# A change to a kernel

A Trainium2 kernel in Tile. Each change is traced through the code before it is run; then its result is given, and at the end why.

## The inputs

From the reference program:

~~~python
kernel_name = 'mk_decoder_postln_d4_seqx_r8_6f4fea'
~~~

The reference program's inputs, by name, type and shape:

~~~text
x: float32 [16, 128, 256]
ctx_2048: float32 [16, 128, 256]
mask_BxSxS2_ff0: float32 [16, 128, 128]
L0_attn_Wq: float32 [256, 2048]
L0_attn_Wk: float32 [256, 2048]
L0_attn_Wv: float32 [256, 2048]
L0_attn_Wa: float32 [256, 16]
L0_attn_ba: float32 [16]
L0_attn_Wb: float32 [256, 16]
L0_attn_bb: float32 [16]
L0_attn_Wg: float32 [256, 2048]
L0_attn_Wo: float32 [2048, 256]
L0_attn_qconv_w: float32 [2048, 1, 4]
L0_attn_qconv_b: float32 [2048]
L0_attn_kconv_w: float32 [2048, 1, 4]
L0_attn_kconv_b: float32 [2048]
L0_attn_vconv_w: float32 [2048, 1, 4]
L0_attn_vconv_b: float32 [2048]
L0_attn_ln_g: float32 [128]
L0_attn_ln_b: float32 [128]
L0_xattn_Wq: float32 [256, 256]
L0_xattn_bq: float32 [256]
L0_xattn_Wk: float32 [256, 256]
L0_xattn_bk: float32 [256]
L0_xattn_Wv: float32 [256, 256]
L0_xattn_bv: float32 [256]
L0_ffn_ln_gamma: float32 [256]
L0_ffn_ln_beta: float32 [256]
L0_ffn_spline_bases: float32 [64, 4, 16]
L0_ffn_spline_slopes: float32 [64, 4, 16]
L0_ffn_output_scale: float32 [64]
L1_attn_W_Q: float32 [16, 256, 16]
L1_attn_W_K: float32 [16, 256, 16]
L1_attn_W_V: float32 [16, 256, 16]
L1_attn_W_G: float32 [256, 256]
L1_attn_W_O: float32 [256, 256]
L1_attn_gn_weight: float32 [256]
L1_attn_gn_bias: float32 [256]
L1_xattn_wq: float32 [256, 256]
L1_xattn_bq: float32 [256]
L1_xattn_wkv: float32 [512, 256]
L1_xattn_bkv: float32 [512]
L1_xattn_wp: float32 [256, 256]
L1_xattn_bp: float32 [256]
L1_ffn_wq_gate: int32 [704, 256]
L1_ffn_s_gate: float32 [704]
L1_ffn_wq_up: int32 [704, 256]
L1_ffn_s_up: float32 [704]
L1_ffn_wq_down: int32 [256, 704]
L1_ffn_s_down: float32 [256]
L2_attn_w_q_down: float32 [192, 256]
L2_attn_q_norm_w: float32 [192]
L2_attn_w_q_up: float32 [3072, 192]
L2_attn_w_kv_down: float32 [128, 256]
L2_attn_kv_norm_w: float32 [64]
L2_attn_w_kv_up: float32 [4096, 64]
L2_attn_w_o: float32 [256, 2048]
L2_ffn_W_g: float32 [1024, 256]
L2_ffn_W_u: float32 [1024, 256]
L2_ffn_W_d: float32 [256, 1024]
L3_attn_W_in: float32 [8512, 256]
L3_attn_conv_w: float32 [4352, 1, 4]
L3_attn_conv_b: float32 [4352]
L3_attn_dt_bias: float32 [64]
L3_attn_A_log: float32 [64]
L3_attn_D_param: float32 [64]
L3_attn_norm_w: float32 [4096]
L3_attn_W_out: float32 [256, 4096]
L3_xattn_gamma: float32 []
L3_ffn_W1: float32 [1024, 256]
L3_ffn_B1: float32 [1024]
L3_ffn_W2: float32 [256, 1024]
L3_ffn_B2: float32 [256]
~~~

## The kernel

This version passes the check below. Parts that the changes do not touch are left out, as marked.

~~~python
import math
from contextlib import ExitStack
import numpy as np
import concourse.bacc as bacc
import concourse.bass as bass
import concourse.tile as tile
from concourse import bass_isa, mybir
from concourse.bass_utils import run_bass_kernel_spmd
F32 = mybir.dt.float32
BF16 = mybir.dt.bfloat16
I32 = mybir.dt.int32
AF = mybir.ActivationFunctionType
ALU = mybir.AluOpType
AX = mybir.AxisListType
PSUM = bass.MemoryType.PSUM
NB = 16
S = 128
D = 256
NG = 4
MAGIC = 12582912.0
BIG = 1.0e30
NSTAGES = 12
class Packer:
    def __init__(self):
        self.at, self.parts, self.n = {}, [], 0
    def add(self, name, a):
        self.at[name] = (self.n, self.n + a.shape[-1])
        self.n += a.shape[-1]
        self.parts.append(a)
    def array(self):
        return np.ascontiguousarray(np.concatenate(self.parts, axis=-1))
def _per_partition(a, width=128):
    a = np.asarray(a)
    n = a.shape[0]
    chunks = -(-n // width)
    if chunks * width != n:
        pad = np.zeros((chunks * width - n,) + a.shape[1:], a.dtype)
        a = np.concatenate([a, pad], axis=0)
    a = a.reshape((chunks, width) + a.shape[1:])
    a = np.moveaxis(a, 1, 0)
    return a.reshape(width, -1)
def _constants():
    f = np.float32
    p = np.arange(128)[:, None]
    t = np.arange(128)[None, :]
    c = {}
    c["ident"] = (p == t).astype(f)
    c["tri_le"] = (p <= t).astype(f)
    c["tri_gt"] = (p > t).astype(f)
    c["tri_s"] = (p <= t).astype(f) / f(128.0)
    lv = [((p >> l) % 2 == 0) & ((t >> l) == (p >> l) + 1) for l in range(7)]
    c["levels"] = np.concatenate([m.astype(f) for m in lv], axis=1)
    c["neg_causal"] = np.where(t > p, f(-(2.0**100)), f(0.0)).astype(f)
    par = (np.arange(128) // 16) % 2
    c["parity"] = np.stack([par == 0, par == 1], axis=1).astype(f)
    c["cidx"] = np.broadcast_to(np.arange(7, -1, -1, dtype=f), (128, 8))
    c["tidx"] = np.broadcast_to(np.arange(63, -1, -1, dtype=f), (128, 64))
    c["iota17"] = np.broadcast_to(np.arange(17, dtype=f), (128, 17))
    c["neghalf"] = np.full((128, 4), -0.5, f)
    gam = (1.0 - np.exp(np.linspace(np.log(1.0 / 32), np.log(1.0 / 64), 16))).astype(f)
    dm = (t - p)[None].astype(np.float64)
    dec = np.where(dm >= 0, gam.astype(np.float64)[:, None, None] ** np.maximum(dm, 0), 0.0)
    dec = dec.reshape(4, 4, 128, 128).transpose(2, 1, 0, 3)
    c["ret_decay"] = dec.reshape(128, 2048).astype(f)
    xscale = (np.arange(0, 16, 2, dtype=f) + f(6.4)) / f(22.4)
    pos = np.arange(128, dtype=f)
    scale = (xscale.astype(np.float64)[None, :] ** (pos[:, None].astype(np.float64) / 64)).astype(f)
    inv = (1.0 / 10000.0 ** (np.arange(8, dtype=np.float64) / 8)).astype(f)
    ang = (pos[:, None] * inv[None, :]).astype(f).astype(np.float64)
    sgn = np.tile(np.array([-1.0, 1.0]), 8)[None, :]
    def terms(sc):
        return (
            np.repeat(np.cos(ang) * sc, 2, axis=1).T,
            (np.repeat(np.sin(ang) * sc, 2, axis=1) * sgn).T,
        )
    cq, sq = terms(scale.astype(np.float64))
    ck, sk = terms(1.0 / scale.astype(np.float64))
    c["xpos_q"] = np.tile(np.concatenate([cq, sq], axis=0), (4, 1)).astype(f)
    c["xpos_kc"] = np.tile(ck, (8, 1)).astype(f)
    c["xpos_ks"] = np.tile(sk, (8, 1)).astype(f)
    inv = (1.0 / 500000.0 ** (np.arange(0, 64, 2, dtype=np.float64) / 64)).astype(f)
    ang = (pos[:, None] * inv[None, :]).astype(f).astype(np.float64)
    sgn = np.tile(np.array([-1.0, 1.0]), 32)[None, :]
    co = np.repeat(np.cos(ang), 2, axis=1)
    si = np.repeat(np.sin(ang), 2, axis=1) * sgn
    c["rope_cT"] = np.tile(co.T, (2, 1)).astype(f)
    c["rope_sT"] = np.tile(si.T, (2, 1)).astype(f)
    c["rope_c"] = co.astype(f)
    c["rope_s"] = si.astype(f)
    return c
def _swap(a, axis):
    n = a.shape[axis]
    return np.take(a, np.arange(n) ^ 1, axis=axis)
def _layout(i):
    i = {k: np.asarray(v) for k, v in i.items()}
    cat = np.concatenate
    d = {}
    d["x"] = i["x"]
    d["ctx"] = i["ctx_2048"]
    d["ctxT"] = i["ctx_2048"].reshape(NB * S, D).T
    d["mask"] = i["mask_BxSxS2_ff0"]
    rows, cols, consts = Packer(), Packer(), Packer()
    def row(name, a):
        rows.add(name, np.asarray(a).reshape(-1))
    def col(name, a, width=128):
        cols.add(name, _per_partition(a, width))
    w = np.stack([i["L0_attn_W" + n].reshape(D, 16, 128) for n in "kqvg"], axis=2)
    d["s0_w"] = w.reshape(D, 16 * 512)
    d["s0_wab"] = cat([i["L0_attn_Wa"], i["L0_attn_Wb"]], axis=1)
    d["s0_wo"] = i["L0_attn_Wo"]
    row("s0_bab", cat([i["L0_attn_ba"], i["L0_attn_bb"]]))
    for n in "kqv":
        col("s0_cw" + n, i[f"L0_attn_{n}conv_w"][:, 0, :])
# ... lines 114 to 119 left out
    col("s1_bk", i["L0_xattn_bk"])
    row("s1_bv", i["L0_xattn_bv"])
    row("s2_g", i["L0_ffn_ln_gamma"])
    row("s2_b", i["L0_ffn_ln_beta"])
# ... lines 124 to 132 left out
    def heads(wt, second):
        both = cat([wt, second], axis=2)
        return both.transpose(1, 0, 2).reshape(D, 512)
    wq, wk = i["L1_attn_W_Q"], i["L1_attn_W_K"]
# ... lines 137 to 182 left out
    col("s9_nw", i["L3_attn_norm_w"])
    row("s9_dtb", i["L3_attn_dt_bias"])
    row("s9_al", i["L3_attn_A_log"])
    row("s10_gamma", i["L3_xattn_gamma"])
    d["s11_w1"] = i["L3_ffn_W1"].T
    d["s11_w2"] = i["L3_ffn_W2"].T
    row("s11_b1", i["L3_ffn_B1"])
    row("s11_b2", i["L3_ffn_B2"])
    for k, v in _constants().items():
        consts.add(k, v)
    d["rows"] = rows.array().reshape(1, -1)
    d["cols"] = cols.array()
    d["consts"] = consts.array()
    d = {k: np.ascontiguousarray(v) for k, v in d.items()}
    return d, {"rows": rows.at, "cols": cols.at, "consts": consts.at}
def bc(ap, *shape):
    return ap.to_broadcast(list(shape))
class Decoder:
    def __init__(self, ctx, nc, tc, aps, out, at, stages):
        self.nc, self.tc, self.a, self.out, self.at = nc, tc, aps, out, at
        self.stages = stages
        self.base = ctx.enter_context(tc.tile_pool(name="base", bufs=1))
        self.small = ctx.enter_context(tc.tile_pool(name="small", bufs=4))
        self.psA = ctx.enter_context(tc.tile_pool(name="psA", bufs=5, space=PSUM))
        self.psB = ctx.enter_context(tc.tile_pool(name="psB", bufs=3, space=PSUM))
        self.setup()
    def ps(self, *shape, dtype=F32):
        return self._bank(self.psA, "A", shape, dtype)
    def pt(self, *shape, dtype=F32):
        return self._bank(self.psB, "B", shape, dtype)
    def _bank(self, pool, tag, shape, dtype):
        n = 512 if dtype == F32 else 1024
        t = pool.tile([128, n], dtype, tag=tag, name="bank" + tag)
        used = math.prod(shape)
        t = t[:, :used]
        if len(shape) > 1:
            names = "abcd"[: len(shape)]
            lhs = " ".join(names)
            t = t.rearrange(
                f"p ({lhs}) -> p {lhs}", **{n: s for n, s in zip(names, shape)}
            )
        return t
    def sm(self, *shape, tag, bufs=None):
        return self.small.tile([128, *shape], F32, tag=tag, name=tag, bufs=bufs)
    def row(self, name):
        lo, hi = self.at["rows"][name]
        return self.rows[:, lo:hi]
    def col(self, name):
        lo, hi = self.at["cols"][name]
        return self.cols[:, lo:hi]
    def const(self, pool, name, engine=None):
        lo, hi = self.at["consts"][name]
        t = pool.tile([128, hi - lo], F32, tag="c_" + name, name="c_" + name)
        (engine or self.nc.sync).dma_start(t, self.a["consts"][:, lo:hi])
        return t
    def setup(self):
        nc, base = self.nc, self.base
        self.ident = self.const(base, "ident")
        self.X = base.tile([128, NB, D], F32, name="X")
# ... lines 242 to 244 left out
        self.xT = base.tile([128, 2, NB * S], F32, name="xT")
        n = self.a["rows"].shape[1]
        self.rows = base.tile([128, n], F32, name="rows")
        nc.gpsimd.dma_start(self.rows, self.a["rows"].to_broadcast([128, n]))
        n = self.a["cols"].shape[1]
        self.cols = base.tile([128, n], F32, name="cols")
        nc.scalar.dma_start(self.cols, self.a["cols"])
        self.neghalf = self.const(base, "neghalf", nc.scalar)
        self.parity = self.const(base, "parity", nc.scalar)
        self.identb = base.tile([128, 128], BF16, name="identb")
        nc.vector.tensor_copy(self.identb, self.ident)
        self.ones = base.tile([128, 1], F32, name="ones")
        nc.vector.memset(self.ones, 1.0)
    def rsqrt(self, out, var, eps, n, scale=None):
        nc = self.nc
        ve = self.sm(4, tag="rs_ve")[:, :n]
        if scale is None:
            nc.gpsimd.tensor_scalar(ve, var, eps, None, ALU.add)
        else:
            nc.gpsimd.tensor_scalar(ve, var, scale, eps, ALU.mult, ALU.add)
        nc.gpsimd.tensor_tensor(out, ve, self.neghalf[:, :n], ALU.pow)
    def moments(self, srcs, eps, tag):
        nc = self.nc
        n = len(srcs)
        mv = self.sm(4, 2, tag=tag + "_mv")
        for j, s in enumerate(srcs):
            st = self.sm(6, tag=tag + "_st", bufs=8)
            nc.vector.bn_stats(st, s)
            nc.vector.bn_aggr(mv[:, j, :], st)
        rstd = self.sm(4, tag=tag + "_rs")
        self.rsqrt(rstd[:, :n], mv[:, :n, 1], eps, n)
        return mv, rstd
    def load_transposed(self, g):
        nc = self.nc
        for half in range(2):
# ... lines 280 to 288 left out
            )
    def finish(self, g, last=False):
        nc = self.nc
        bs = range(4 * g, 4 * g + 4)
        mv, rstd = self.moments([self.X[:, b, :] for b in bs], 1e-5, "ln")
        for j, b in enumerate(bs):
            nc.vector.tensor_scalar(
                self.X[:, b, :], self.X[:, b, :], mv[:, j, 0:1], rstd[:, j : j + 1],
                ALU.subtract, ALU.mult,
            )
        if last:
            nc.sync.dma_start(
                self.out.rearrange("b s d -> s b d")[:, 4 * g : 4 * g + 4, :],
                self.X[:, 4 * g : 4 * g + 4, :],
            )
        else:
            self.load_transposed(g)
    def xTs(self, k, b, n=1):
        return self.xT[:, k, b * S : (b + n) * S]
    def mm(self, out, lhsT, rhs, k=0, n=1):
        self.nc.tensor.matmul(out, lhsT=lhsT, rhs=rhs, start=(k == 0), stop=(k == n - 1))
    def run(self):
# ... lines 311 to 316 left out
        def open_weights(n):
            cm = tc.tile_pool(name=f"w{n}", bufs=1, side=sides[n % 2])
            pool = cm.__enter__()
            weights[n] = (cm, getattr(self, f"w{n}")(pool))
        open_weights(names[0])
        for j, n in enumerate(names):
# ... lines 323 to 325 left out
            with tc.tile_pool(name=f"k{n}", bufs=2, side=sides[n % 2]) as wk:
                getattr(self, f"s{n}")(wk, w, n == names[-1])
            cm.__exit__(None, None, None)
    def w0(self, pool):
        nc = self.nc
        w = {}
        w["tri_le"] = self.const(pool, "tri_le", nc.scalar)
        w["tri_gt"] = self.const(pool, "tri_gt", nc.scalar)
        w["tri_s"] = self.const(pool, "tri_s", nc.scalar)
        w["levels"] = self.const(pool, "levels", nc.scalar)
        w["wab"] = pool.tile([128, 2, 32], F32, name="wab")
        nc.sync.dma_start(w["wab"], self.a["s0_wab"].rearrange("(k p) c -> p k c", p=128))
        return w
    def conv_silu(self, wk, dst, p, cw, cb, tag):
        nc = self.nc
        acc = wk.tile([128, 4, 128], F32, tag=tag + "_acc", name="acc")
        nc.scalar.activation(acc, p, AF.Identity, scale=cw[:, 3:4], bias=cb)
        for s in (1, 2, 3):
            nc.vector.scalar_tensor_tensor(
                acc[:, :, s:], p[:, :, : S - s], cw[:, 3 - s : 4 - s], acc[:, :, s:],
                ALU.mult, ALU.add,
            )
        th = wk.tile([128, 4, 128], F32, tag=tag + "_th", name="th")
        nc.scalar.activation(th, acc, AF.Tanh)
        nc.vector.scalar_tensor_tensor(dst, th, 1.0, acc, ALU.add, ALU.mult)
    def s0(self, wk, w, last):
        nc = self.nc
        one = wk.tile([128, 3 * 64 + 3 * 16 + 2], F32, name="half_cols", bufs=1)
        lo = self.at["cols"]["s0_cwk"][0]
# ... lines 355 to 359 left out
        z = wk.tile([128, NB, 32], F32, name="zab", bufs=1)
        la = wk.tile([128, NB, 16], F32, name="la", bufs=1)
        be = wk.tile([128, NB, 16], F32, name="be", bufs=1)
# ... lines 363 to 372 left out
        tmp = wk.tile([128, NB, 16], F32, name="la_tmp", bufs=1)
        nc.vector.scalar_tensor_tensor(tmp, za, -1.0, za, ALU.mult, ALU.min)
        nc.scalar.activation(tmp, tmp, AF.Exp)
        nc.scalar.activation(tmp, tmp, AF.Ln, bias=1.0)
        nc.vector.scalar_tensor_tensor(la, za, 0.0, tmp, ALU.min, ALU.subtract)
        levels = w["levels"].rearrange("p (l t) -> p l t", l=7)
        for hp in range(8):
            wh = wk.tile([128, 2, 1024], F32, tag="wh", name="wh")
# ... lines 381 to 384 left out
            wo = wk.tile([128, 2, D], F32, tag="wo", name="wo")
# ... lines 386 to 408 left out
    def s0_unit(self, wk, w, levels, g, h, wh, cw, cb, lng, lnb, la, be):
        nc = self.nc
        def t4(tag, bufs=None):
            return wk.tile([128, 4, 128], F32, tag=tag, name=tag, bufs=bufs)
        kq = wk.tile([128, 2, 4, 128], F32, tag="kq", name="kq")
# ... lines 414 to 423 left out
        nc.scalar.activation(gT, p, AF.Tanh, scale=0.5)
# ... lines 425 to 460 left out
        def level(l):
            t = t4("lv", bufs=3)
            nc.gpsimd.tensor_tensor(t, mT, bc(levels[:, l : l + 1, :], 128, 4, 128), ALU.mult)
            return t
# ... lines 465 to 511 left out
        on = t4("on")
# ... lines 513 to 520 left out
        nc.scalar.activation(oT, p, AF.Identity, scale=lng, bias=lnb)
        nc.vector.scalar_tensor_tensor(oT, gT, 1.0, oT, ALU.add, ALU.mult)
        return oT
    def w1(self, pool):
        w = pool.tile([128, 2, 768], F32, name="w1")
        self.nc.sync.dma_start(w, self.a["s1_w"].rearrange("(k p) c -> p k c", p=128))
        return w
    def s1(self, wk, w, last):
        nc = self.nc
        for g in range(NG):
            mask = wk.tile([128, 4, 128], F32, tag="mask", name="mask")
# ... lines 532 to 534 left out
            qk = wk.tile([128, 2, 2, 4, 128], F32, tag="qk", name="qk")
# ... lines 536 to 546 left out
            v = wk.tile([128, 4, D], F32, tag="v1", name="v1")
# ... lines 548 to 560 left out
            sc = wk.tile([128, 4, 128], F32, tag="sc", name="sc")
# ... lines 562 to 573 left out
            scT = wk.tile([128, 4, 128], F32, tag="scT", name="scT")
# ... lines 575 to 586 left out
    def w2(self, pool):
        nc = self.nc
        w = {n: self.const(pool, n, nc.scalar) for n in ("cidx", "tidx", "iota17")}
        w["sl"] = pool.tile([128, 2, 16], F32, name="sl2")
        nc.sync.dma_start(w["sl"], self.a["s2_sl"].rearrange("(c p) g -> p c g", p=128))
        w["tbl"] = pool.tile([64, 132], F32, name="tbl2")
        nc.sync.dma_start(w["tbl"][:, :129], self.a["s2_tbl"])
        return w
    def s2(self, wk, w, last):
        nc = self.nc
        one = dict(bufs=1)
        ss = wk.tile([128, 2], F32, name="ss2", **one)
# ... lines 599 to 603 left out
        slope = wk.tile([128, D], F32, name="slope2", **one)
        nc.vector.tensor_copy(slope, p.rearrange("p c t -> p (c t)"))
        oh_all = wk.tile([128, NB, 64], F32, name="oh2", **one)
        xs_all = wk.tile([128, NB, 4], F32, name="xs2", **one)
        run = wk.tile([128, 2, 64], F32, name="run2", **one)
# ... lines 609 to 611 left out
        for g in range(NG):
            bs = range(4 * g, 4 * g + 4)
            xf = wk.tile([128, 4, D], F32, tag="xf2", name="xf2")
# ... lines 615 to 622 left out
            sg = wk.tile([128, 4, D], F32, tag="sg2", name="sg2")
            nc.scalar.activation(sg, xf, AF.Sign)
            nc.gpsimd.tensor_tensor(sg, sg, bc(slope.unsqueeze(1), 128, 4, D), ALU.mult)
            ts = wk.tile([128, 4, 64], F32, tag="ts2", name="ts2")
# ... lines 627 to 630 left out
            cs = wk.tile([128, 4, 8], F32, tag="cs2", name="cs2")
# ... lines 632 to 663 left out
            away = wk.tile([128, 4, 64], F32, tag="away2", name="away2")
            nc.vector.tensor_scalar(away, oh, -BIG, BIG, ALU.mult, ALU.add)
            for e, (red, comb) in enumerate(((ALU.min, ALU.add), (ALU.max, ALU.subtract))):
                ext = self.sm(4, tag="ext2")
                nc.vector.tensor_reduce(ext, xs, AX.X, red)
                cand = wk.tile([128, 4, 64], F32, tag="cand2", name="cand2")
                nc.vector.tensor_tensor(cand, oh, bc(ext.unsqueeze(2), 128, 4, 64), ALU.mult)
                nc.vector.tensor_tensor(cand, cand, away, comb)
                m = wk.tile([128, 64], F32, tag="m2", name="m2")
# ... lines 673 to 680 left out
        for g in range(NG):
# ... lines 682 to 686 left out
            ohT = wk.tile([64, 4, 128], F32, tag="ohT2", name="ohT2")
            nc.scalar.copy(ohT, p[:64])
            gt = wk.tile([128, 4, 131], F32, tag="gt2", name="gt2")
# ... lines 690 to 704 left out
            ge = wk.tile([128, 16, 17], F32, tag="ge2", name="ge2")
# ... lines 706 to 711 left out
            ohg = wk.tile([128, 16, 16], F32, tag="ohg2", name="ohg2")
            nc.vector.tensor_tensor(ohg, ge[:, :, :16], ge[:, :, 1:], ALU.subtract)
            sel = []
            for e in range(2):
                pr = wk.tile([128, 4, 64], F32, tag="pr2", name="pr2")
# ... lines 717 to 728 left out
            full = wk.tile([128, 4, D], F32, tag="xf2", name="full2")
# ... lines 730 to 738 left out
    def w3(self, pool):
        nc = self.nc
        w = {n: self.const(pool, n, nc.scalar) for n in ("xpos_q", "xpos_kc", "xpos_ks", "ret_decay")}
        w["wqk"] = pool.tile([128, 2, 1536], F32, name="wqk3")
        nc.sync.dma_start(w["wqk"], self.a["s3_wqk"].rearrange("(k p) c -> p k c", p=128))
        w["wvg"] = pool.tile([128, 2, 512], F32, name="wvg3")
        nc.sync.dma_start(w["wvg"], self.a["s3_wvg"].rearrange("(k p) c -> p k c", p=128))
        w["wo"] = pool.tile([128, 2, D], F32, name="wo3")
        nc.sync.dma_start(w["wo"], self.a["s3_wo"].rearrange("(k p) c -> p k c", p=128))
        return w
    def s3(self, wk, w, last):
        nc = self.nc
        dec = w["ret_decay"].rearrange("p (i c t) -> p i c t", i=4, c=4)
        for g in range(NG):
            q = wk.tile([128, 4, 4, 128], F32, tag="q3", name="q3")
            kk = wk.tile([128, 4, 4, 128], F32, tag="k3", name="k3")
            for c in range(4):
# ... lines 756 to 762 left out
                def tab(n):
                    return bc(w[n].unsqueeze(1), 128, 4, 128)
                nc.vector.tensor_tensor(q[:, c], ps[0], tab("xpos_q"), ALU.mult)
                t = wk.tile([128, 4, 128], F32, tag="t3", name="t3")
# ... lines 767 to 769 left out
            for j in range(4):
# ... lines 771 to 774 left out
                v = wk.tile([128, D], F32, tag="v3", name="v3")
                nc.scalar.copy(v, p[:, :D])
                gate = wk.tile([128, D], F32, tag="gate3", name="gate3")
# ... lines 778 to 783 left out
                ret = wk.tile([128, 4, 4, 128], F32, tag="ret3", name="ret3")
# ... lines 785 to 794 left out
                yc = wk.tile([128, 16, 16], F32, tag="yc3", name="yc3")
                nc.vector.tensor_tensor(yc, y, bc(mean.unsqueeze(2), 128, 16, 16), ALU.subtract)
                sq = wk.tile([128, 16, 16], F32, tag="sq3", name="sq3")
# ... lines 798 to 811 left out
    def project(self, wk, y, wo, b, tag, bias=None):
# ... lines 813 to 816 left out
        yT = wk.tile([128, 2, 128], F32, tag="yT" + tag, name="yT")
# ... lines 818 to 827 left out
        rs = self.sm(4, tag="qr" + tag)[:, :n]
        nc.vector.tensor_reduce(s, src, AX.X, ALU.max, apply_absolute_value=True)
# ... lines 830 to 838 left out
    def w4(self, pool):
        nc = self.nc
        w = {}
        for n in ("wq", "wp"):
            w[n] = pool.tile([128, 2, D], F32, name=n + "4")
            nc.sync.dma_start(w[n], self.a["s4_" + n].rearrange("(c p) e -> p c e", p=128))
        w["wkv"] = pool.tile([128, 2, 512], F32, name="wkv4")
        nc.sync.dma_start(w["wkv"], self.a["s4_wkv"].rearrange("(k p) c -> p k c", p=128))
        return w
    def s4(self, wk, w, last):
        nc = self.nc
        wT = {}
        for n in ("wq", "wp"):
# ... lines 852 to 856 left out
            wT[n] = wk.tile([128, 2, D], F32, name=n + "T4", bufs=1)
            nc.scalar.copy(wT[n].rearrange("p k (c f) -> p k c f", c=2), p)
        bkm = wk.tile([128, 2, 2], F32, name="bkm4", bufs=1)
        for par in range(2):
# ... lines 861 to 863 left out
        vaug = [wk.tile([128, 4, 16, 17], F32, name=f"vaug4_{n}", bufs=1) for n in range(2)]
        for t in vaug:
            nc.vector.memset(t[:, :, :, 16:17], 1.0)
        scale = 0.25
        for g in range(NG):
            ctxT = wk.tile([128, 2, 512], F32, tag="ctxT4", name="ctxT4")
# ... lines 870 to 873 left out
            xd = wk.tile([128, 4, D], F32, tag="xd4", name="xd4")
            self.qdq(wk, xd, self.X[:, 4 * g : 4 * g + 4, :], 4, "x4")
            xdT = wk.tile([128, 2, 4, 128], F32, tag="xdT4", name="xdT4")
            self.transpose4(xdT, xd)
            q = wk.tile([128, 2, 4, 128], F32, tag="q4", name="q4")
            kk = wk.tile([128, 2, 4, 2, 128], F32, tag="k4", name="k4")
# ... lines 880 to 907 left out
            o = wk.tile([128, 4, D], F32, tag="o4", name="o4")
            for j in range(4):
# ... lines 910 to 915 left out
                e = wk.tile([128, 4, 4, 128], F32, tag="e4", name="e4")
                eT = wk.tile([128, 4, 4, 128], F32, tag="eT4", name="eT4")
# ... lines 918 to 942 left out
            od = wk.tile([128, 4, D], F32, tag="od4", name="od4")
# ... lines 944 to 947 left out
    def transpose4(self, dst, src):
        nc = self.nc
        for half in range(2):
            p = self.pt(2, 2, 128)
            for j in range(2):
                for k in range(2):
                    nc.tensor.transpose(
                        p[:, k, j, :], src[:, 2 * half + j, 128 * k : 128 * k + 128], self.ident
                    )
            nc.scalar.copy(dst[:, :, 2 * half : 2 * half + 2, :], p)
    HID5 = 704
    def w5(self, pool):
        nc = self.nc
        w = {"gu_i": pool.tile([128, 2, 2, 704], I32, name="gu5i")}
        nc.sync.dma_start(w["gu_i"], self.a["s5_wgu"].rearrange("(k p) m h -> p k m h", p=128))
        w["d_i"] = pool.tile([128, 6, D], I32, name="d5i")
        nc.sync.dma_start(
            w["d_i"][:, :5, :], self.a["s5_wd"][:640, :].rearrange("(c p) d -> p c d", p=128)
        )
        nc.sync.dma_start(w["d_i"][:64, 5, :], self.a["s5_wd"][640:, :])
        return w
    def s5(self, wk, w, last):
        nc = self.nc
        gu = wk.tile([128, 2, 2, 704], F32, name="gu5", bufs=1)
        nc.vector.tensor_scalar(gu, w["gu_i"], 128.0, None, ALU.subtract)
        wd = wk.tile([128, 6, D], F32, name="d5", bufs=1)
        nc.gpsimd.tensor_scalar(wd[:, :5, :], w["d_i"][:, :5, :], 128.0, None, ALU.subtract)
        nc.gpsimd.tensor_scalar(wd[:64, 5, :], w["d_i"][:64, 5, :], 128.0, None, ALU.subtract)
        for g in range(NG):
            hT = wk.tile([128, 6, 512], F32, tag="h5", name="h5")
            for c in range(6):
# ... lines 979 to 987 left out
                t = wk.tile([128, 512], F32, tag="t5", name="t5")
# ... lines 989 to 992 left out
            for half in range(2):
# ... lines 994 to 999 left out
                t = wk.tile([128, 2, D], F32, tag="y5", name="y5")
# ... lines 1001 to 1004 left out
    def w6(self, pool):
        nc = self.nc
        w = {n: self.const(pool, n, nc.scalar) for n in ("rope_cT", "rope_sT", "rope_c", "rope_s", "neg_causal")}
        w["d"] = pool.tile([128, 2, 384], F32, name="wd6")
        nc.sync.dma_start(w["d"], self.a["s6_wd"].rearrange("(k p) c -> p k c", p=128))
        return w
    def s6(self, wk, w, last):
        nc = self.nc
        neg = wk.tile([128, 128], BF16, name="neg6", bufs=1)
        nc.vector.tensor_copy(neg, w["neg_causal"])
        cqT = wk.tile([128, NB * S], F32, name="cqT6", bufs=1)
        cqT2 = wk.tile([64, NB * S], F32, name="cqT26", bufs=1)
        ckT = wk.tile([64, NB * S], F32, name="ckT6", bufs=1)
        krT = wk.tile([128, 2, NB * S], F32, name="krT6", bufs=1)
# ... lines 1019 to 1021 left out
        for b in range(NB):
# ... lines 1023 to 1025 left out
            junk = wk.tile([128, 192], F32, tag="junk6", name="junk6")
# ... lines 1027 to 1032 left out
            t = wk.tile([128, 384], F32, tag="t6", name="t6")
            nc.vector.tensor_scalar(t[:, :192], p[:, :192], rs[:, 0:1], None, ALU.mult)
            nc.vector.tensor_scalar(t[:, 192:256], p[:, 192:256], rs[:, 1:2], None, ALU.mult)
            u = wk.tile([128, 128], F32, tag="u6", name="u6")
# ... lines 1037 to 1053 left out
        scale = 1.0 / math.sqrt(192.0)
        for hq in range(4):
            wq1 = wk.tile([128, 1024], F32, tag="wq16", name="wq16")
            wq2 = wk.tile([64, 1024], F32, tag="wq26", name="wq26")
            wkv = wk.tile([64, 1024], F32, tag="wkv6", name="wkv6")
            wo = wk.tile([128, 4, D], F32, tag="wo6", name="wo6")
# ... lines 1060 to 1066 left out
            for g in range(NG):
                ts = slice(g * 512, g * 512 + 512)
                q = wk.tile([128, 4, 4, 128], F32, tag="q6", name="q6")
                qr = wk.tile([128, 2, 4, 128], F32, tag="qr6", name="qr6")
                kk = wk.tile([128, 4, 4, 128], F32, tag="k6", name="k6")
                v = wk.tile([128, 4, 512], F32, tag="v6", name="v6")
                def up(lo):
                    p = self.ps(4, 128)
                    self.mm(p, wq1[:, lo : lo + 128], cqT[:, ts], 0, 2)
                    self.mm(p, wq2[:, lo : lo + 128], cqT2[:, ts], 1, 2)
                    return p
# ... lines 1078 to 1082 left out
                for n in range(2):
                    p = up(512 + 128 * n)
                    t = wk.tile([128, 4, 128], F32, tag="e6", name="t26")
# ... lines 1086 to 1097 left out
                for j in range(4):
# ... lines 1099 to 1108 left out
                    e = wk.tile([128, 4, 128], F32, tag="e6", name="e6")
                    rs = self.sm(4, tag="rse6")
                    for h in range(4):
# ... lines 1112 to 1114 left out
                        )
                    nc.vector.reciprocal(rs, rs)
                    nc.gpsimd.tensor_tensor(e, e, bc(rs.unsqueeze(2), 128, 4, 128), ALU.mult)
                    p = self.pt(4, 128)
                    for h in range(4):
                        nc.tensor.transpose(p[:, h, :], e[:, h, :], self.ident)
                    eT = wk.tile([128, 4, 128], F32, tag="eT6", name="eT6")
                    nc.vector.tensor_copy(eT, p)
                    p = self.ps(4, 128)
                    for h in range(4):
                        self.mm(p[:, h, :], v[:, j, 128 * h : 128 * h + 128], eT[:, h, :])
                    oT = wk.tile([128, 4, 128], F32, tag="oT6", name="oT6")
                    nc.vector.tensor_copy(oT, p)
# ... lines 1128 to 1131 left out
                if hq == 3:
                    self.finish(g, last)
    def w7(self, pool):
        return None
    def s7(self, wk, w, last):
        self.width_attention(wk, None, last)
    def w10(self, pool):
        return None
    def s10(self, wk, w, last):
        self.width_attention(wk, self.row("s10_gamma"), last)
    def width_attention(self, wk, gamma, last):
        nc = self.nc
        scale = 0.25
        vaug = [wk.tile([128, 2, 4, 8, 17], F32, name=f"vaug7_{n}", bufs=1) for n in range(2)]
        for t in vaug:
            nc.vector.memset(t.rearrange("p n j h d -> p (n j h) d")[:, :, 16:17], 1.0)
        for g in range(NG):
            bsl = slice(4 * g, 4 * g + 4)
            ctx = wk.tile([128, 4, D], F32, tag="ctx7", name="ctx7")
            nc.sync.dma_start(ctx, self.a["ctx"][bsl].rearrange("b s d -> s b d"))
            ctxT = wk.tile([128, 2, 512], F32, tag="ctxT7", name="ctxT7")
            nc.sync.dma_start(
                ctxT,
                self.a["ctxT"][:, g * 512 : g * 512 + 512].rearrange("(k p) t -> p k t", p=128),
            )
            va = vaug[g % 2]
            for n in range(2):
                nc.gpsimd.tensor_copy(
                    va[:, n].rearrange("p j h d -> p (j h) d")[:, :, :16],
                    ctxT[:, n, :].rearrange("p (h d) -> p h d", d=16),
                )
            ceo = wk.tile([128, 4, 2, D], F32, tag="ceo7", name="ceo7")
            for par in range(2):
                nc.vector.tensor_scalar(
                    ceo[:, :, par, :], ctx, self.parity[:, par : par + 1], None, ALU.mult
                )
            for j in range(4):
                b = 4 * g + j
                po = self.pt(2, 128)
                for mc in range(2):
                    e = wk.tile([128, 8, D], F32, tag="e7", name="e7")
                    eT = wk.tile([128, 2, 8, 128], F32, tag="eT7", name="eT7")
                    nm = self.sm(8, tag="nm7")
                    banks = [self.ps(2, D) for _ in range(4)]
                    for i in range(4):
                        r = slice(32 * i, 32 * i + 32)
                        self.mm(banks[i], self.X[r, b, 128 * mc : 128 * mc + 128], ceo[r, j])
                    for i in range(4):
                        ni = nm[:, 2 * i : 2 * i + 2]
                        nc.vector.tensor_reduce(ni, banks[i], AX.X, ALU.max)
                        nc.vector.tensor_scalar(ni, ni, -scale, None, ALU.mult)
                        for par in range(2):
                            nc.scalar.activation(
                                e[:, 2 * i + par, :], banks[i][:, par, :], AF.Exp,
                                scale=scale, bias=ni[:, par : par + 1],
                            )
                    for n in range(2):
                        for hh in range(2):
                            p = self.pt(4, 128)
                            for h in range(4):
                                nc.tensor.transpose(
                                    p[:, h, :], e[:, 4 * hh + h, 128 * n : 128 * n + 128], self.ident
                                )
                            if hh:
                                nc.vector.tensor_copy(eT[:, n, 4 * hh : 4 * hh + 4, :], p)
                            else:
                                nc.scalar.copy(eT[:, n, 4 * hh : 4 * hh + 4, :], p)
                    p = self.ps(8, 17)
                    for h in range(8):
                        for n in range(2):
                            self.mm(p[:, h, :], eT[:, n, h, :], va[:, n, j, h, :], n, 2)
                    rs = self.sm(8, tag="rs7")
                    nc.vector.reciprocal(rs, p[:, :, 16])
                    o = wk.tile([128, 8, 16], F32, tag="o7", name="o7")
                    nc.vector.tensor_tensor(
                        o, p[:, :, :16], bc(rs.unsqueeze(2), 128, 8, 16), ALU.mult
                    )
                    nc.tensor.transpose(po[:, mc, :], o.rearrange("p h d -> p (h d)"), self.ident)
                xb = self.X[:, b, :]
                pf = po.rearrange("p m t -> p (m t)")
                if gamma is None:
                    nc.vector.tensor_tensor(xb, pf, xb, ALU.add)
                else:
                    nc.vector.scalar_tensor_tensor(xb, pf, gamma, xb, ALU.mult, ALU.add)
            self.finish(g, last)
    def w8(self, pool):
        nc = self.nc
        w = {"gu": pool.tile([128, 2, 2, 1024], F32, name="gu8")}
        nc.sync.dma_start(w["gu"], self.a["s8_wgu"].rearrange("(k p) m h -> p k m h", p=128))
        w["d"] = pool.tile([128, 8, D], F32, name="d8")
        nc.sync.dma_start(w["d"], self.a["s8_wd"].rearrange("(c p) d -> p c d", p=128))
        return w
    def quantise(self, wk, src, tag):
# ... lines 1225 to 1228 left out
        s = self.sm(4, tag="s" + tag)[:, :n]
        nc.vector.tensor_reduce(am, src, AX.X, ALU.max, apply_absolute_value=True)
        nc.vector.reciprocal(s, am)
        nc.vector.tensor_scalar(s, s, 127.0, None, ALU.mult)
        q = wk.tile([128, n, m], BF16, tag="q" + tag, name="q" + tag)
        for j in range(n):
            t = wk.tile([128, m], F32, tag="t" + tag, name="t" + tag)
# ... lines 1236 to 1238 left out
    def s8(self, wk, w, last):
        nc = self.nc
        gu = wk.tile([128, 2, 2, 1024], BF16, name="sgu8", bufs=1)
# ... lines 1242 to 1244 left out
        for g in range(NG):
            bs = range(4 * g, 4 * g + 4)
            mv, rstd = self.moments([self.X[:, b, :] for b in bs], 1e-8, "ln8")
            xh = wk.tile([128, 4, D], F32, tag="xh8", name="xh8")
# ... lines 1249 to 1260 left out
            qT = wk.tile([128, 2, 512], BF16, tag="qT8", name="qT8")
# ... lines 1262 to 1265 left out
            rsb = wk.tile([128, 512], F32, tag="rsb8", name="rsb8")
            nc.scalar.copy(rsb, p.rearrange("p j t -> p (j t)"))
            hT = wk.tile([128, 8, 512], F32, tag="h8", name="h8")
            for c in range(8):
# ... lines 1270 to 1275 left out
                t = wk.tile([128, 512], F32, tag="t28", name="t28")
# ... lines 1277 to 1287 left out
    def w9(self, pool):
        nc = self.nc
        w = {n: self.const(pool, n, nc.scalar) for n in ("tri_le", "tri_gt")}
        w["bcd"] = pool.tile([128, 2, 320], F32, name="bcd9")
        nc.sync.dma_start(w["bcd"], self.a["s9_wbcd"].rearrange("(k p) c -> p k c", p=128))
        return w
    def s9(self, wk, w, last):
        nc = self.nc
        one = dict(bufs=1)
        half = wk.tile([128, 34 * 5], F32, name="half9", **one)
        lo = self.at["cols"]["s9_cw"][0]
# ... lines 1299 to 1301 left out
        dt = wk.tile([128, NB, 64], F32, name="dt9", **one)
        da = wk.tile([128, NB, 64], F32, name="da9", **one)
        ea = wk.tile([128, 64], F32, name="ea9", **one)
# ... lines 1305 to 1316 left out
        nc.scalar.activation(da, da, AF.Ln, bias=1.0)
# ... lines 1318 to 1322 left out
        gm = wk.tile([128, NB, 128], F32, name="gm9", **one)
        tri4 = bc(w["tri_le"].unsqueeze(1), 128, 4, 128)
        for g in range(NG):
            bcT = wk.tile([128, 2, 4, 128], F32, tag="bcT9", name="bcT9")
# ... lines 1327 to 1335 left out
        yacc = wk.tile([128, NB, D], F32, name="yacc9", **one)
        sq = wk.tile([128, NB * S], F32, name="sq9", **one)
        for cp in range(16):
            wzx = wk.tile([128, 2, 512], F32, tag="wzx9", name="wzx9")
# ... lines 1340 to 1343 left out
            wo = wk.tile([128, 2, D], F32, tag="wo9", name="wo9")
# ... lines 1345 to 1387 left out
    def s9_unit(self, wk, w, g, c, wzx, cw, cb, dt, da, gm, sq):
        nc = self.nc
        def t4(tag, bufs=None):
            return wk.tile([128, 4, 128], F32, tag=tag, name=tag, bufs=bufs)
# ... lines 1392 to 1397 left out
        nc.scalar.activation(th, p, AF.Tanh, scale=0.5)
# ... lines 1399 to 1408 left out
        xdt = wk.tile([128, 4, 2, 64], F32, tag="xdt9", name="xdt9")
# ... lines 1410 to 1413 left out
        for hh in range(2):
# ... lines 1415 to 1435 left out
        else:
            s2 = wk.tile([128, 512], F32, tag="s29", name="s29")
# ... lines 1438 to 1440 left out
    def w11(self, pool):
        nc = self.nc
        w = {"w1": pool.tile([128, 2, 1024], F32, name="w111")}
        nc.sync.dma_start(w["w1"], self.a["s11_w1"].rearrange("(k p) h -> p k h", p=128))
        w["w2"] = pool.tile([128, 8, D], F32, name="w211")
        nc.sync.dma_start(w["w2"], self.a["s11_w2"].rearrange("(c p) d -> p c d", p=128))
        return w
    def s11(self, wk, w, last):
        nc = self.nc
        wq, sw = {}, {}
        for n in ("w1", "w2"):
            src = w[n].rearrange("p a b -> p (a b)")
            am = wk.tile([128, 1], F32, name=f"am_{n}", bufs=1)
            nc.vector.tensor_reduce(am, src, AX.X, ALU.max, apply_absolute_value=True)
            al = wk.tile([128, 1], F32, name=f"al_{n}", bufs=1)
            nc.gpsimd.partition_all_reduce(al, am, 128, bass_isa.ReduceOp.max)
            s = wk.tile([128, 1], F32, name=f"s_{n}", bufs=1)
# ... lines 1458 to 1460 left out
            q = wk.tile(list(w[n].shape), BF16, name=f"q_{n}", bufs=1)
# ... lines 1462 to 1464 left out
        for g in range(NG):
# ... lines 1466 to 1472 left out
            xqT = wk.tile([128, 2, 4, 128], BF16, tag="xqT11", name="xqT11")
            nc.scalar.copy(xqT, p)
            for j in range(4):
                b = 4 * g + j
                h = wk.tile([128, 1, 1024], F32, tag="h11", name="h11")
# ... lines 1478 to 1492 left out
                hqT = wk.tile([128, 8, 128], BF16, tag="hqT11", name="hqT11")
# ... lines 1494 to 1497 left out
                y = wk.tile([128, D], F32, tag="y11", name="y11")
# ... lines 1499 to 1501 left out
def build(nc, arrays, at, stages):
    aps = {
        k: nc.dram_tensor(f"in_{k}", v.shape, mybir.dt.from_np(v.dtype), kind="ExternalInput").ap()
        for k, v in arrays.items()
    }
    out = nc.dram_tensor("out_x", (NB, S, D), F32, kind="ExternalOutput").ap()
    with tile.TileContext(nc) as tc, ExitStack() as ctx:
        Decoder(ctx, nc, tc, aps, out, at, stages).run()
def kernel(**inputs):
    arrays, at = _layout(inputs)
    nc = bacc.Bacc("TRN2", target_bir_lowering=False, num_devices=1)
    build(nc, arrays, at, range(NSTAGES))
    r = run_bass_kernel_spmd(nc, [{f"in_{k}": v for k, v in arrays.items()}], core_ids=[0])
    return r.results[0]["out_x"]
~~~

## The check

Each version is built for the chip and then run in the instruction-level simulator with its race detector on. The run must end, and the outputs must be finite and agree with the reference within bounds. A version can fail by a data race, a semaphore race, a deadlock, NaN or inf, wrong values, a read of memory that it has not written, or a refusal by the build. The simulator fills memory that was never written with NaN and refuses most reads of bytes that still belong to an earlier tile. Tile gives a tile its slot at its first write; tiles of one tag take their slots in the order in which the code first writes them, while other ready work may be reordered; a deadlock over slots is found when the kernel is built. The race detector takes semaphore waits and drains, with what follows from them, as order. Queue order serves between TensorE's matmuls and transposes, except in the row-tile case below; on another engine it does not order a compute instruction's write after an earlier compute instruction's read, whatever the distance. It also counts as data races, when nothing orders them, two engines on one PSUM bank and 32-partition quadrant, reads included; two matmuls from different row tiles of one tiling mode into one bank and quadrant; and two Pool instructions in which different Q7 cores both read or both write the same 16 partitions, the cores being counted from each operand's start partition. A wait on an engine's compute instruction covers its earlier compute instructions. Most reads of SBUF or PSUM bytes last written under another tensor's name are refused, padding included.

## Change 1, to the kernel above

~~~diff
--- before.py
+++ after.py
@@ -53,6 +53,7 @@
     c["neg_causal"] = np.where(t > p, f(-(2.0**100)), f(0.0)).astype(f)
     par = (np.arange(128) // 16) % 2
     c["parity"] = np.stack([par == 0, par == 1], axis=1).astype(f)
+    c["one_of_32"] = np.broadcast_to((np.arange(32) == 0).astype(f), (128, 32))
     c["cidx"] = np.broadcast_to(np.arange(7, -1, -1, dtype=f), (128, 8))
     c["tidx"] = np.broadcast_to(np.arange(63, -1, -1, dtype=f), (128, 64))
     c["iota17"] = np.broadcast_to(np.arange(17, dtype=f), (128, 17))
@@ -99,6 +100,22 @@
     d["ctx"] = i["ctx_2048"]
     d["ctxT"] = i["ctx_2048"].reshape(NB * S, D).T
     d["mask"] = i["mask_BxSxS2_ff0"]
+    ctx = i["ctx_2048"]
+    tok = np.arange(S)
+    par = (tok // 16) % 2
+    eo = np.zeros((S, NB, 2, D), np.float32)
+    for e in range(2):
+        eo[par == e, :, e, :] = ctx.transpose(1, 0, 2)[par == e]
+    d["ctx_eo"] = eo.reshape(S, -1)
+    e1 = eo.copy()
+    for e in range(2):
+        e1[(tok % 32) == 16 * (1 - e), :, e, :] = 1.0
+    d["ctx_e1"] = e1.reshape(S, -1)
+    vp = np.zeros((2, 128, NB, 8, 32), np.float32)
+    cv = ctx.transpose(2, 0, 1).reshape(2, 128, NB, 8, 16)
+    vp[:, :, :, 0::2, :16] = cv[:, :, :, 0::2]
+    vp[:, :, :, 1::2, 16:] = cv[:, :, :, 1::2]
+    d["ctx_vp"] = vp.transpose(1, 2, 0, 3, 4).reshape(128, -1)
     rows, cols, consts = Packer(), Packer(), Packer()
     def row(name, a):
         rows.add(name, np.asarray(a).reshape(-1))
@@ -197,6 +214,14 @@
     return d, {"rows": rows.at, "cols": cols.at, "consts": consts.at}
 def bc(ap, *shape):
     return ap.to_broadcast(list(shape))
+def in_flight(units, n):
+    active, units = [], iter(units)
+    while True:
+        while len(active) < n and (u := next(units, None)) is not None:
+            active.append(u)
+        if not active:
+            return
+        active = [u for u in active if next(u, active) is not active]
 class Decoder:
     def __init__(self, ctx, nc, tc, aps, out, at, stages):
         self.nc, self.tc, self.a, self.out, self.at = nc, tc, aps, out, at
@@ -1132,88 +1157,105 @@
                 if hq == 3:
                     self.finish(g, last)
     def w7(self, pool):
-        return None
+        return self.const(pool, "one_of_32", self.nc.scalar)
     def s7(self, wk, w, last):
-        self.width_attention(wk, None, last)
+        self.width_attention(wk, w, None, last)
     def w10(self, pool):
-        return None
+        return self.const(pool, "one_of_32", self.nc.scalar)
     def s10(self, wk, w, last):
-        self.width_attention(wk, self.row("s10_gamma"), last)
-    def width_attention(self, wk, gamma, last):
+        self.width_attention(wk, w, self.row("s10_gamma"), last)
+    def width_attention(self, wk, one, gamma, last):
+        nc = self.nc
+        npad = [wk.tile([128, 512], F32, name=f"npad7_{n}", bufs=1) for n in range(3)]
+        for t in npad:
+            nc.gpsimd.memset(t, 0.0)
+        in_flight(
+            (self.width_unit(wk, one, gamma, npad[b % 3], b, last) for b in range(NB)), 3
+        )
+    def width_unit(self, wk, one, gamma, npad, b, last):
         nc = self.nc
         scale = 0.25
-        vaug = [wk.tile([128, 2, 4, 8, 17], F32, name=f"vaug7_{n}", bufs=1) for n in range(2)]
-        for t in vaug:
-            nc.vector.memset(t.rearrange("p n j h d -> p (n j h) d")[:, :, 16:17], 1.0)
-        for g in range(NG):
-            bsl = slice(4 * g, 4 * g + 4)
-            ctx = wk.tile([128, 4, D], F32, tag="ctx7", name="ctx7")
-            nc.sync.dma_start(ctx, self.a["ctx"][bsl].rearrange("b s d -> s b d"))
-            ctxT = wk.tile([128, 2, 512], F32, tag="ctxT7", name="ctxT7")
-            nc.sync.dma_start(
-                ctxT,
-                self.a["ctxT"][:, g * 512 : g * 512 + 512].rearrange("(k p) t -> p k t", p=128),
-            )
-            va = vaug[g % 2]
-            for n in range(2):
-                nc.gpsimd.tensor_copy(
-                    va[:, n].rearrange("p j h d -> p (j h) d")[:, :, :16],
-                    ctxT[:, n, :].rearrange("p (h d) -> p h d", d=16),
+        eo = wk.tile([128, 2, D], F32, tag="eo7", name="eo7", bufs=3)
+        e1 = wk.tile([128, 2, D], F32, tag="e17", name="e17", bufs=3)
+        vp = wk.tile([128, 2, 8, 32], F32, tag="vp7", name="vp7", bufs=3)
+        cs = slice(b * 512, b * 512 + 512)
+        nc.sync.dma_start(eo.rearrange("p r n -> p (r n)"), self.a["ctx_eo"][:, cs])
+        nc.sync.dma_start(e1.rearrange("p r n -> p (r n)"), self.a["ctx_e1"][:, cs])
+        nc.sync.dma_start(vp.rearrange("p k h d -> p (k h d)"), self.a["ctx_vp"][:, cs])
+        xb = self.X[:, b, :]
+        for mc in range(2):
+            banks = [self.ps(2, D) for _ in range(4)]
+            for i in range(4):
+                r = slice(32 * i, 32 * i + 32)
+                self.mm(banks[i], self.X[r, b, 128 * mc : 128 * mc + 128], eo[r])
+            for i in range(4):
+                lo = 128 * mc + 32 * i + 16
+                nc.vector.tensor_reduce(
+                    npad[:, lo : lo + 241 : 240], banks[i], AX.X, ALU.max, negate=True
                 )
-            ceo = wk.tile([128, 4, 2, D], F32, tag="ceo7", name="ceo7")
+            yield
+        pm = self.pt(2, 2, 128)
+        for r in range(2):
+            for mc in range(2):
+                lo = 256 * r + 128 * mc
+                self.mm(pm[:, r, mc, :], npad[:, lo : lo + 128], self.ident)
+        xp = wk.tile([128, 2, D], F32, tag="xp7", name="xp7")
+        for r in range(2):
+            nc.vector.scalar_tensor_tensor(
+                xp[:, r, :], xb, self.parity[:, r : r + 1],
+                pm[:, r].rearrange("p m t -> p (m t)"), ALU.mult, ALU.add,
+            )
+        yield
+        e = wk.tile([128, 2, 4, 2, D], F32, tag="e7", name="e7")
+        for n in range(2):
+            banks = [self.ps(2, D) for _ in range(4)]
             for par in range(2):
-                nc.vector.tensor_scalar(
-                    ceo[:, :, par, :], ctx, self.parity[:, par : par + 1], None, ALU.mult
+                for i in range(4):
+                    r = slice(32 * i, 32 * i + 32)
+                    self.mm(banks[i][:, par, :], e1[r, par, 128 * n : 128 * n + 128], xp[r, par, :])
+            for i in range(4):
+                nc.scalar.activation(e[:, n, i], banks[i], AF.Exp, scale=scale)
+            yield
+        pd = self.pt(512)
+        for n in range(2):
+            for i in range(4):
+                self.mm(
+                    pd[32 * i : 32 * i + 32, :], one, e[:, n, i].rearrange("p r t -> p (r t)"), n, 2
                 )
-            for j in range(4):
-                b = 4 * g + j
-                po = self.pt(2, 128)
-                for mc in range(2):
-                    e = wk.tile([128, 8, D], F32, tag="e7", name="e7")
-                    eT = wk.tile([128, 2, 8, 128], F32, tag="eT7", name="eT7")
-                    nm = self.sm(8, tag="nm7")
-                    banks = [self.ps(2, D) for _ in range(4)]
-                    for i in range(4):
-                        r = slice(32 * i, 32 * i + 32)
-                        self.mm(banks[i], self.X[r, b, 128 * mc : 128 * mc + 128], ceo[r, j])
-                    for i in range(4):
-                        ni = nm[:, 2 * i : 2 * i + 2]
-                        nc.vector.tensor_reduce(ni, banks[i], AX.X, ALU.max)
-                        nc.vector.tensor_scalar(ni, ni, -scale, None, ALU.mult)
-                        for par in range(2):
-                            nc.scalar.activation(
-                                e[:, 2 * i + par, :], banks[i][:, par, :], AF.Exp,
-                                scale=scale, bias=ni[:, par : par + 1],
-                            )
-                    for n in range(2):
-                        for hh in range(2):
-                            p = self.pt(4, 128)
-                            for h in range(4):
-                                nc.tensor.transpose(
-                                    p[:, h, :], e[:, 4 * hh + h, 128 * n : 128 * n + 128], self.ident
-                                )
-                            if hh:
-                                nc.vector.tensor_copy(eT[:, n, 4 * hh : 4 * hh + 4, :], p)
-                            else:
-                                nc.scalar.copy(eT[:, n, 4 * hh : 4 * hh + 4, :], p)
-                    p = self.ps(8, 17)
-                    for h in range(8):
-                        for n in range(2):
-                            self.mm(p[:, h, :], eT[:, n, h, :], va[:, n, j, h, :], n, 2)
-                    rs = self.sm(8, tag="rs7")
-                    nc.vector.reciprocal(rs, p[:, :, 16])
-                    o = wk.tile([128, 8, 16], F32, tag="o7", name="o7")
-                    nc.vector.tensor_tensor(
-                        o, p[:, :, :16], bc(rs.unsqueeze(2), 128, 8, 16), ALU.mult
-                    )
-                    nc.tensor.transpose(po[:, mc, :], o.rearrange("p h d -> p (h d)"), self.ident)
-                xb = self.X[:, b, :]
-                pf = po.rearrange("p m t -> p (m t)")
-                if gamma is None:
-                    nc.vector.tensor_tensor(xb, pf, xb, ALU.add)
-                else:
-                    nc.vector.scalar_tensor_tensor(xb, pf, gamma, xb, ALU.mult, ALU.add)
-            self.finish(g, last)
+        po = self.pt(D)
+        for k in range(4):
+            for i in range(4):
+                n, par = k // 2, k % 2
+                self.mm(
+                    po[32 * i : 32 * i + 32, :], vp[:, n, 2 * i + par, :], e[:, n, i, par, :], k, 4
+                )
+        ds = wk.tile([128, 4, 128], F32, tag="ds7", name="ds7")
+        nc.scalar.copy(ds.rearrange("p k t -> p (k t)"), pd)
+        o = wk.tile([128, D], F32, tag="o7", name="o7")
+        nc.scalar.copy(o, po)
+        yield
+        pr = self.pt(2, 2, 128)
+        for k in range(4):
+            nc.tensor.transpose(pr[:, k // 2, k % 2, :], ds[:, k, :], self.ident)
+        rr = self.sm(2, 4, 2, tag="rr7")
+        nc.vector.reciprocal(
+            rr.rearrange("p m i r -> p r m i"), pr[:, :, :, 0:128:32]
+        )
+        rw = wk.tile([128, 2, 8, 16], F32, tag="rw7", name="rw7")
+        nc.vector.tensor_copy(rw, bc(rr.rearrange("p m i r -> p m (i r)").unsqueeze(3), 128, 2, 8, 16))
+        yield
+        pb = self.pt(2, 128)
+        for mc in range(2):
+            self.mm(pb[:, mc, :], rw[:, mc].rearrange("p h d -> p (h d)"), self.ident)
+        y = wk.tile([128, D], F32, tag="y7", name="y7")
+        nc.vector.tensor_tensor(y, o, pb.rearrange("p m t -> p (m t)"), ALU.mult)
+        if gamma is None:
+            nc.gpsimd.tensor_tensor(xb, xb, y, ALU.add)
+        else:
+            nc.vector.scalar_tensor_tensor(xb, y, gamma, xb, ALU.mult, ALU.add)
+        if b % 4 == 3:
+            yield
+            self.finish(b // 4, last)
     def w8(self, pool):
         nc = self.nc
         w = {"gu": pool.tile([128, 2, 2, 1024], F32, name="gu8")}
~~~

### Trace

1. The diff, in order.
 - `_constants`: adds `one_of_32`, [128, 32], column 0 equal to one.
 - `_layout`: adds the DRAM arrays `ctx_eo`, `ctx_e1` and `ctx_vp`, each 16 × 512 columns.
 - `in_flight`: a round-robin driver over generators.
 - `w7`/`w10`: load `c_one_of_32`. `s7`/`s10` pass it on.
 - `width_attention`: three zeroed `npad7_n` [128, 512], then `width_unit` per batch, with 3 units in flight.
 - `width_unit`: tags `eo7`, `e17`, `vp7` with bufs=3; `xp7`, `e7`, `ds7`, `o7`, `rw7`, `y7` with the pool default; `rr7` in `small` (4). PSUM tag A (5 slots) for groups of four banks, tag B (3 slots) for `pm`, `pd`, `po`, `pr`, `pb`.
 - The old `vaug7`, `ctx7`, `ctxT7`, `ceo7`, `eT7` and `nm7` go.

2. Input widths. `eo` is (128, 16, 2, 256), so batch b begins at 512·b, which matches `cs`. `vp` after the transpose is (128, NB, 2, 8, 32), and 2·8·32 = 512 matches too. The last slice is 7680:8192, inside the array. The DMAs write all of `eo`, `e1` and `vp` before any matmul reads them. `_layout` is partly left out, so whether a hidden line uses `ctx` or `par` cannot be said.

3. Do the negated maxima land in the right rows? `lo = 128*mc + 32*i + 16`. For mc=0, i=0 the columns are 16 and 256; for mc=1, i=3 they are 240 and 480. The slice end, 481, is within 512. Column 16 of half r=0 is token 16, and `e1` has ones for e=0 where `tok % 32 == 16`. Column 256 is token 0 of half r=1, where e=1 has its ones. The product of `npad` with the identity transposes these to the partitions, and `parity` zeroes `xb` there. Each score becomes s − max. The other columns of `npad` are zero from the memset. Closed.

4. PSUM rules. The first group uses K=32 row tiles, and row tile i writes only `banks[i]`; the second group does likewise, its two halves at disjoint columns with one matmul each. No tile in `banks` receives two row tiles. `pd[32*i : 32*i + 32, :]` uses K=128 and column tile i. Its 512 fp32 fill one bank. `start` falls at n=0 in each quadrant, and the zero region per the Trainium skill's PSUM page is bank × written quadrants, so quadrants do not disturb each other. `po` with k=0..3 behaves the same way. Closed.

5. Denominators. Row 32i of `pd` holds the sum for (par, t), and the other rows hold zero. After the four transposes, `pr[:, :, :, 0:128:32]` takes only the four sums. `rr` viewed as p r m i has shape [128, 2, 2, 4], equal to the input's. `rw` gives (i r) repeated 16 times, and the last product puts it on partitions h·16+d, matching `o`. In the changed lines Pool touches only `npad`, `xb` and `y`, all SBUF. The values hold.

6. Which units run together? `while len(active) < n` fills the list with U0, U1 and U2 before any is advanced. Then each round advances each by one yield. The units are in lockstep: U0, U1, U2 all run stage 0, then all run stage 1, and so on. Stages: S0 mc=0 banks, S1 mc=1 banks, S2 `pm` and `xp`, S3 banks and exp for n=0, S4 the same for n=1, S5 `pd`/`po`, S6 `pr`, S7 `pb`.

7. How many slots do the tiles that cross a yield have? The pool is `tc.tile_pool(name=f"k{n}", bufs=2, ...)`. The three DMA tiles carry `bufs=3`, but `xp = wk.tile([128, 2, D], F32, tag="xp7", name="xp7")` carries none, so it has 2 slots for 3 live units. A short count does not stall for ever by itself: U2's `xp` could simply wait while U0 goes ahead. The question is whether U0 can go ahead far enough to release its slot.

8. Follow `xp7`. U0.xp is written in S2 to slot 0 and U1.xp to slot 1. U2.xp waits for U0.xp's release. U0.xp is read by
 `self.mm(banks[i][:, par, :], e1[r, par, ...], xp[r, par, :])`
 for n=0 in S3 and for n=1 in S4, so it is released only after U0's S4 matmuls.
 Tag A first writes, in code order after S1, are U0.S3, U1.S3, U2.S3, U0.S4.
 U0.S3 and U1.S3 can be written: they need U0.xp and U1.xp, and their exps free the banks. U2.S3's four banks are first written by matmuls that read U2.xp, which does not exist yet. U0.S4's banks are of the same tag and come later in the code, so they may not be first written before U2.S3's.
 The cycle is U2.xp → release of U0.xp → U0.S4 matmuls → first write of U2.S3 banks → U2.xp. Reordering of ready work does not break it, since the blocked step is a first write within one tag.

9. Could U0.xp's release come earlier? It depends on all accessors, and n=1 reads `xp` in both parities. Could U1 free a slot? U1.S4 lies even later in tag A. Could tag B matter? U2's `pm` merely occupies one of 3 slots. Nothing escapes.

10. `e7` as a second check. It also has 2 slots. U2.S3's exps need a slot that U0.e gives up only after S5. If U2.xp existed, U2.S3's four banks would stay unread, leaving one of five A slots, while U0.S4 needs all four of its banks before U0.e is complete and S5 can read it. A second cycle of the same kind exists, independent of the strict tag order.

11. Remaining tags. `npad[b % 3]` is private to a unit in flight, and the next user, U3, starts after U0 ends or is ordered by tracked dependencies. `ds7` and `o7` have 2 slots and are read in later rounds: U2.ds waits for U0's S6 transposes into `pr`, a tag B tile after U2's `pd`/`po`. U2.pd and U2.po can be written into two of three slots, leaving one for U0.pr, so `ds7` alone would not block there; `o7`, held to S7, adds pressure. None of this is reached first. SBUF: the new tags take about 70 KiB (e7 is 2 × 16 KiB), roughly what was removed, so space is no concern.

12. Weighing: the arithmetic, bank sharing and operand rules hold. Two slot cycles occur already with the first three batches of stage 7, on every schedule that respects first-write order within a tag. The forecast is a deadlock over slots, found when the kernel is built; no race or numerical fault precedes it.

Verdict before the run: it deadlocks (chance of passing: 4 in 100).

### Result

The version deadlocked.

~~~text
DeadlockException: Deadlock detected!
Tile e17_26409 (needed by I-26412, InstDMACopy from kernel.py::1183) is waiting for a slot of tag 'e17' (without tag= or offset=, a tile's tag is its name) of pool 'k7' (bufs=3); all of that tag's slots are held by e17_26061, e17_26079, e17_26097.
Tile vp7_26410 (needed by I-26413, InstDMACopy from kernel.py::1184) is waiting for a slot of tag 'vp7' (without tag= or offset=, a tile's tag is its name) of pool 'k7' (bufs=3); all of that tag's slots are held by vp7_26062, vp7_26080, vp7_26098.
Tile eo7_26789 (needed by I-26792, InstDMACopy from kernel.py::1182) is waiting for a slot of tag 'eo7' (without tag= or offset=, a tile's tag is its name) of pool 'k7' (bufs=3); all of that tag's slots are held by eo7_26408, eo7_26426, eo7_26444.
Tile xp7_26171 (needed by I-26172, InstTensorScalarPtr from kernel.py::1204) is waiting for a slot of tag 'xp7' (without tag= or offset=, a tile's tag is its name) of pool 'k7' (bufs=2); all of that tag's slots are held by xp7_26155, xp7_26163.
Tile bankB_26303 (needed by I-26304, InstMatmult from kernel.py::334) is waiting for a slot of tag 'B' of pool 'psB' (bufs=3); all of that tag's slots are held by bankB_26166, bankB_26273, bankB_26282.
If the tiles on a line above must be live at the same time, raise bufs= for their tag or give some of them another tag.
  line 1555, in kernel: build(nc, arrays, at, range(NSTAGES))
  line 1550, in build: with tile.TileContext(nc) as tc, ExitStack() as ctx:
~~~

## Trying a fix

Steps 7 and 8 found it: xp7_26171 is U2's, and xp7_26155 and xp7_26163, U0's and U1's, fill bufs=2. Step 10's `e7` is short likewise. `ds7`, `o7` and `rw7` also cross a yield, so all five tags need three slots.

~~~diff
--- before.py
+++ after.py
@@ -1200,5 +1200,5 @@
                 lo = 256 * r + 128 * mc
                 self.mm(pm[:, r, mc, :], npad[:, lo : lo + 128], self.ident)
-        xp = wk.tile([128, 2, D], F32, tag="xp7", name="xp7")
+        xp = wk.tile([128, 2, D], F32, tag="xp7", name="xp7", bufs=3)
         for r in range(2):
             nc.vector.scalar_tensor_tensor(
@@ -1207,5 +1207,5 @@
             )
         yield
-        e = wk.tile([128, 2, 4, 2, D], F32, tag="e7", name="e7")
+        e = wk.tile([128, 2, 4, 2, D], F32, tag="e7", name="e7", bufs=3)
         for n in range(2):
             banks = [self.ps(2, D) for _ in range(4)]
@@ -1230,7 +1230,7 @@
                     po[32 * i : 32 * i + 32, :], vp[:, n, 2 * i + par, :], e[:, n, i, par, :], k, 4
                 )
-        ds = wk.tile([128, 4, 128], F32, tag="ds7", name="ds7")
+        ds = wk.tile([128, 4, 128], F32, tag="ds7", name="ds7", bufs=3)
         nc.scalar.copy(ds.rearrange("p k t -> p (k t)"), pd)
-        o = wk.tile([128, D], F32, tag="o7", name="o7")
+        o = wk.tile([128, D], F32, tag="o7", name="o7", bufs=3)
         nc.scalar.copy(o, po)
         yield
@@ -1242,5 +1242,5 @@
             rr.rearrange("p m i r -> p r m i"), pr[:, :, :, 0:128:32]
         )
-        rw = wk.tile([128, 2, 8, 16], F32, tag="rw7", name="rw7")
+        rw = wk.tile([128, 2, 8, 16], F32, tag="rw7", name="rw7", bufs=3)
         nc.vector.tensor_copy(rw, bc(rr.rearrange("p m i r -> p m (i r)").unsqueeze(3), 128, 2, 8, 16))
         yield
~~~

Each tile that crosses a yield now has three slots for three units. PSUM tiles never cross one: tag A holds at most four of five, tag B at most two of three. Every slot wait therefore points back in code order. The patch adds 22 KiB, for about 92 KiB in the pool, below the printed tiles of stage 6. A numerical or race fault hidden by the failed build is the remaining risk. Chance of passing: 90 in 100.

The patched version passed the check.

The run confirms that three slots at all five tags free the build and that no second fault hides; the patched version was not run on a chip. It cures the fault, three units in flight kept, and gives up only 22 KiB. "all five tags need three slots" is too strong: `ds7` alone would not block by step 11, and at two slots `o7` and `rw7` only delay unit 2; `e7` at two slots delays it too, as the hindsight shows. The counts "at most four of five" and "at most two of three" hold for one unit's stage, not for the tag: the message shows all three tag B slots held, by tiles of more than one unit. No run tested any hunk alone.

## Why change 1 failed

The deciding rule is the stated one that tiles of one tag are first written in code order: unit 0's n=1 banks cannot pass unit 2's n=0 banks, whose matmuls read the missing `xp`. The message names no tag "A" wait; that link comes from code and rule. Before the change each batch ran to its end before the next in the code, so two slots were enough.

On a chip. The build stops while the instructions are being ordered, so no program exists and nothing reaches a chip.

The trace in hindsight. Step 8 decided it.

Step 10 is false in "independent of the strict tag order". Its `e7` cycle needs unit 2's n=0 banks claimed before unit 0's n=1 banks, which is that order; were unit 0 first, its four banks would be read and freed. Even in that order the cycle does not close, so step 12's "Two slot cycles" is false as well. Unit 0's n=1 group needs four banks but not at once: in the fifth slot, both halves of one bank can be written ahead of the other banks' matmuls, since ready work may be reordered, and the exp then frees the slot for the next bank. With `xp7` at three slots, `e7` at two would by the stated rules only delay unit 2; that was not run.

The 70 KiB sum recounts correctly. The remark on hidden `_layout` lines is closed by the pass of the patched version, which left them as they were.

To carry over. When a loop is turned into units advanced in rounds, count for every tag crossing a yield the live units against its `bufs`, then check whether the read that frees the oldest slot sits behind a first write, in another tag, that needs the missing tile.
